# A change to a kernel

A Trainium2 kernel in Tile for eight cores. Each change is traced through the code before it is run; then its result is given, and at the end why.

## The reference

~~~python
import numpy as np
import jax
import jax.numpy as jnp
def _softmax(x, axis=-1):
    return jax.nn.softmax(x, axis=axis)
def _gelu(x):
    return jax.nn.gelu(x, approximate=True)
def _silu(x):
    return jax.nn.silu(x)
def _sigmoid(x):
    return jax.nn.sigmoid(x)
def _layernorm(x, axis=-1, eps=1e-05):
    m = jnp.mean(x, axis=axis, keepdims=True)
    v = jnp.var(x, axis=axis, keepdims=True)
    return (x - m) / jnp.sqrt(v + eps)
def _scatter_add(tgt, idx, src, axis=0):
    return tgt.at[idx].add(src)
def _segment_sum(src, seg, n):
    return jax.ops.segment_sum(src, seg, n)
kernel_name = 'mk_recurrent_d1_jaxref_r2_9a3359'
def setup_float32(seed: int=0):
    np.random.seed(seed)
    _w = jnp.asarray
    def _L0_attn_setup():
        import jax, jax.numpy as jnp
        import numpy as np
        D_MODEL = 512
        N_HEADS = 16
        D_K = D_MODEL // N_HEADS
        WINDOW = 256
        NEG_INF = -1e+30
        key = jax.random.key(0)
        ks = jax.random.split(key, 9)
        d = D_MODEL
        scale = 0.02
        return {'x': jax.random.normal(ks[0], (1, 1024, d), dtype=jnp.float32), 'Wq': jax.random.normal(ks[1], (d, d), dtype=jnp.float32) * scale, 'bq': jax.random.normal(ks[2], (d,), dtype=jnp.float32) * scale, 'Wk': jax.random.normal(ks[3], (d, d), dtype=jnp.float32) * scale, 'bk': jax.random.normal(ks[4], (d,), dtype=jnp.float32) * scale, 'Wv': jax.random.normal(ks[5], (d, d), dtype=jnp.float32) * scale, 'bv': jax.random.normal(ks[6], (d,), dtype=jnp.float32) * scale, 'Wo': jax.random.normal(ks[7], (d, d), dtype=jnp.float32) * scale, 'bo': jax.random.normal(ks[8], (d,), dtype=jnp.float32) * scale}
    _L0_attn_in = _L0_attn_setup()
    def _L0_ffn_setup():
        import jax, jax.numpy as jnp
        import numpy as np
        MAX_VAL = 100.0
        key = jax.random.key(0)
        k1, k2, k3 = jax.random.split(key, 3)
        B, S, D_IN, D_OUT = (4, 4096, 512, 512)
        x = jax.random.normal(k1, (B, S, D_IN), dtype=jnp.float32)
        weights = jax.random.normal(k2, (D_OUT, D_IN), dtype=jnp.float32)
        scale = jnp.ones((D_OUT,), dtype=jnp.float32)
        bias = jax.random.normal(k3, (D_OUT,), dtype=jnp.float32)
        return {'x': x, 'weights': weights, 'scale': scale, 'bias': bias}
    _L0_ffn_in = _L0_ffn_setup()
    _d = {'L0_attn_x': _L0_attn_in['x'], 'L0_attn_Wq': _L0_attn_in['Wq'], 'L0_attn_bq': _L0_attn_in['bq'], 'L0_attn_Wk': _L0_attn_in['Wk'], 'L0_attn_bk': _L0_attn_in['bk'], 'L0_attn_Wv': _L0_attn_in['Wv'], 'L0_attn_bv': _L0_attn_in['bv'], 'L0_attn_Wo': _L0_attn_in['Wo'], 'L0_attn_bo': _L0_attn_in['bo'], 'L0_ffn_weights': _L0_ffn_in['weights'], 'L0_ffn_scale': _L0_ffn_in['scale'], 'L0_ffn_bias': _L0_ffn_in['bias']}
    _x0 = _d['L0_attn_x']
    _d['L0_attn_x'] = jax.random.normal(jax.random.fold_in(jax.random.key(0), 1), (8, 1024, 512), dtype=_x0.dtype)
    del _x0
    return _d
def reference_float32(L0_attn_x, L0_attn_Wq, L0_attn_bq, L0_attn_Wk, L0_attn_bk, L0_attn_Wv, L0_attn_bv, L0_attn_Wo, L0_attn_bo, L0_ffn_weights, L0_ffn_scale, L0_ffn_bias):
    def _L0_attn_ref(x, Wq, bq, Wk, bk, Wv, bv, Wo, bo):
        import jax, jax.numpy as jnp
        import numpy as np
        D_MODEL = 512
        N_HEADS = 16
        D_K = D_MODEL // N_HEADS
        WINDOW = 256
        NEG_INF = -1e+30
        B, L, D = x.shape
        H, dk, W = (N_HEADS, D_K, WINDOW)
        def proj(Wm, bm):
            y = jnp.einsum('bld,ed->ble', x, Wm) + bm
            return y.reshape(B, L, H, dk).transpose(0, 2, 1, 3)
        q = proj(Wq, bq)
        k = proj(Wk, bk)
        v = proj(Wv, bv)
        scores = jnp.einsum('bhid,bhjd->bhij', q, k) / jnp.sqrt(jnp.asarray(dk, x.dtype))
        if W < L:
            im = jnp.arange(L) % W
            tile_mask = im[:, None] >= im[None, :]
            scores = jnp.where(tile_mask, scores, NEG_INF)
        probs = jax.nn.softmax(scores, axis=-1)
        attn = jnp.einsum('bhij,bhjd->bhid', probs, v)
        out = attn.transpose(0, 2, 1, 3).reshape(B, L, D)
        out = jnp.einsum('bld,ed->ble', out, Wo) + bo
        return out
    def _L0_ffn_ref(x, weights, scale, bias):
        import jax, jax.numpy as jnp
        import numpy as np
        MAX_VAL = 100.0
        w = (weights >= 0.0).astype(x.dtype) * 2.0 - 1.0
        y = jnp.einsum('bsi,oi->bso', x, w)
        y = y * scale + bias
        y = jnp.clip(y, -MAX_VAL, MAX_VAL)
        return y
    x = L0_attn_x
    xn = _layernorm(x, axis=-1)
    s = _L0_attn_ref(xn, L0_attn_Wq, L0_attn_bq, L0_attn_Wk, L0_attn_bk, L0_attn_Wv, L0_attn_bv, L0_attn_Wo, L0_attn_bo)
    g = _silu(_L0_ffn_ref(xn, L0_ffn_weights, L0_ffn_scale, L0_ffn_bias))
    x = x + s * g
    return x
_drawn_inputs = setup_float32
def setup_float32(seed=0):
    import zlib
    import numpy as np
    out = dict(_drawn_inputs(seed))
    spreads = {'L0_ffn_scale': (1.0, 0.2)}
    factors = {'L0_attn_bq': 22.212, 'L0_attn_bk': 64.0, 'L0_ffn_bias': 3.253}
    for name, (base, spread) in spreads.items():
        noise = np.random.default_rng([zlib.crc32(name.encode()), seed]).standard_normal(out[name].shape)
        drawn = base * np.exp(spread * noise) if base else spread * noise
        out[name] = jnp.asarray(drawn.astype(out[name].dtype))
    for name, factor in factors.items():
        out[name] = (out[name] * factor).astype(out[name].dtype)
    return out
def setup_inputs():
    return {k: jnp.asarray(v).astype(jnp.bfloat16) for k, v in setup_float32(0).items()}
def reference(**inputs):
    out = reference_float32(**{k: v.astype(jnp.float32) for k, v in inputs.items()})
    return jax.tree.map(lambda v: v.astype(jnp.bfloat16), out)
~~~

## The kernel

This version passes the check below.

~~~python
import numpy as np
import concourse.tile as tile
from concourse import mybir
from concourse.libnrt import PhysicalAddress, get_dma_mask_from_physical, logical_to_physical_core_id
BF = mybir.dt.bfloat16
F32 = mybir.dt.float32
ALU = mybir.AluOpType
ACT = mybir.ActivationFunctionType
SCALE = float(1.0 / np.sqrt(32.0))
POOL, SP = mybir.EngineType.Pool, mybir.EngineType.SP
def to_rank0(arm, rank=None):
    rank = arm.logical % 8 if rank is None else rank
    first = arm.logical - arm.logical % 8
    src = logical_to_physical_core_id(first + rank, arm.node_id_4, trn_type="TRN2")
    dst = logical_to_physical_core_id(first, arm.node_id_4, trn_type="TRN2")
    return PhysicalAddress.from_phys(dst), get_dma_mask_from_physical(src, dst)
def input_shard_spec():
    return {"L0_attn_x": (("core_a", "core_b", "hbm"), None, None)}
def kernel(tc, ins, outs):
    nc = tc.nc
    x = ins["L0_attn_x"]
    out = outs[0]
    Wq, Wk, Wv, Wo, Wf = "L0_attn_Wq", "L0_attn_Wk", "L0_attn_Wv", "L0_attn_Wo", "L0_ffn_weights"
    with (
        tc.sbuf_pool(name="const", bufs=1) as cp,
        tc.sbuf_pool(name="work", bufs=2) as wp,
        tc.psum_pool(name="ps_sc", bufs=3) as ps_sc,
        tc.psum_pool(name="ps_o", bufs=1) as ps_o,
        tc.psum_pool(name="ps_p", bufs=1) as ps_p,
    ):
        x_sb = cp.tile([128, 8, 512], BF, name="x_sb")
        xr = x[0].rearrange("(c b r) d -> c r b d", c=4, b=8, r=32)
        w_sb = {k: cp.tile([128, 4, 512], BF, name="w_" + k) for k in (Wq, Wk, Wv, Wf, Wo)}
        def load_x(b0, b1, engs):
            for c in range(4):
                engs[c % len(engs)].dma_start(x_sb[c * 32:(c + 1) * 32, b0:b1, :], xr[c][:, b0:b1, :])
        def load_w(key, eng, e0=0, e1=4):
            eng.dma_start(w_sb[key][:, e0:e1, :], ins[key][e0 * 128:e1 * 128, :].rearrange("(c p) d -> p c d", p=128))
        def load_row(key):
            t = cp.tile([128, 512], BF, name="r_" + key)
            nc.sync.dma_start(t[:], ins[key][None, :].broadcast_to([128, 512]))
            return t
        load_x(0, 2, (nc.sync, nc.scalar))
        load_w(Wk, nc.sync, 0, 1)
        load_w(Wq, nc.scalar, 0, 1)
        load_w(Wk, nc.sync, 1, 4)
        load_w(Wq, nc.scalar, 1, 4)
        load_w(Wv, nc.sync)
        load_x(2, 4, (nc.sync,))
        bv = load_row("L0_attn_bv")
        load_w(Wf, nc.sync)
        fb = load_row("L0_ffn_bias")
        load_w(Wo, nc.sync)
        load_x(4, 8, (nc.sync,))
        bo = load_row("L0_attn_bo")
        def load_col(key):
            t = cp.tile([128, 4], BF, name="c_" + key)
            nc.gpsimd.dma_start(t[:], ins[key].rearrange("(c p) -> p c", p=128), allow_slow_non_contiguous=True)
            return t
        ident = cp.tile([128, 128], BF, name="ident")
        nc.gpsimd.memset(ident[:], 1.0)
        nc.gpsimd.affine_select(out=ident[:], in_=ident[:], compare_op=ALU.is_equal, fill=0.0, base=0, pattern=[[-1, 128]], channel_multiplier=1)
        mhalf = cp.tile([128, 8], F32, name="mhalf")
        nc.gpsimd.memset(mhalf[:], -0.5)
        bkq = cp.tile([128, 4, 2], F32, name="bkq")
        bq = load_col("L0_attn_bq")
        bk = load_col("L0_attn_bk")
        sc_b = load_col("L0_ffn_scale")
        mask = cp.tile([128, 4, 32], BF, name="mask")
        def build_mask():
            nc.gpsimd.tensor_copy(bkq[:, :, 0], bk[:])
            nc.gpsimd.tensor_copy(bkq[:, :, 1], bq[:])
            nc.gpsimd.memset(mask[:], 1.0)
            for c in range(4):
                nc.gpsimd.affine_select(out=mask[c * 32:(c + 1) * 32], in_=mask[c * 32:(c + 1) * 32], compare_op=ALU.is_ge, fill=0.0,
                                        base=0, pattern=[[0, 4], [1, 32]], channel_multiplier=-1)
            nc.gpsimd.memset(V[:, :, :, 32:33], 1.0)
            nc.gpsimd.tensor_copy(scf[:], sc_b[:])
            nc.gpsimd.tensor_scalar(fbh[:], fb[:], 0.5, None, ALU.mult)
        maskf = mask[:].rearrange("p c r -> p (c r)")
        xn = cp.tile([128, 8, 512], BF, name="xn")
        xnT = cp.tile([128, 4, 1024], BF, name="xnT")
        WTqk = cp.tile([128, 2, 4, 512], BF, name="wT_qk")
        WT = {k: cp.tile([128, 4, 512], BF, name="wT_" + k) for k in (Wv, Wf, Wo)}
        WT[Wq] = WTqk[:, 0]
        WT[Wk] = WTqk[:, 1]
        KQT = [cp.tile([128, 2, 1024], BF, name=f"KQT{g}") for g in range(4)]
        KT = [t[:, 0] for t in KQT]
        QT = [t[:, 1] for t in KQT]
        V = cp.tile([128, 8, 16, 33], BF, name="V")
        G = cp.tile([128, 8, 512], BF, name="G")
        GB = cp.tile([128, 8, 512], BF, name="GB")
        attn = xn
        every = cp.tile([128, 8, 8, 512], BF, name="every")
        stats = cp.tile([128, 8, 6], F32, name="stats")
        mv = cp.tile([128, 8, 2], F32, name="mv")
        ve = cp.tile([128, 8], F32, name="ve")
        rstd = cp.tile([128, 8], F32, name="rstd")
        scf = cp.tile([128, 4], F32, name="scf")
        wbin = cp.tile([128, 4, 512], BF, name="wbin")
        fbh = cp.tile([128, 512], BF, name="fbh")
        def ptile(pool, shape, dt):
            if pool == "pp":
                return ps_p.tile(shape, dt, tag="pp", name="fill_pp")
            return ps_sc.tile(shape, dt, tag="sc", name="fill_sc")
        def copy(eng, dst, src):
            if eng == "A":
                nc.scalar.copy(dst, src)
            else:
                nc.vector.tensor_copy(dst, src)
        def add_col(eng, dst, src, col):
            if eng == "A":
                nc.scalar.activation(dst, src, ACT.Identity, bias=col)
            else:
                nc.vector.tensor_scalar(dst, src, col, None, ALU.add)
        def ln_bn(b):
            nc.vector.bn_stats(stats[:, b, :], x_sb[:, b, :])
        def ln_rstd(c):
            b0, b1 = 2 * c, 2 * c + 2
            for b in range(b0, b1):
                nc.vector.bn_aggr(mv[:, b, :], stats[:, b, :])
            nc.vector.tensor_scalar(ve[:, b0:b1], mv[:, b0:b1, 1], 1e-5, None, ALU.add)
            nc.gpsimd.tensor_tensor(rstd[:, b0:b1], ve[:, b0:b1], mhalf[:, b0:b1], ALU.pow)
        def ln_apply(c):
            for b in range(2 * c, 2 * c + 2):
                nc.vector.tensor_scalar(xn[:, b, :], x_sb[:, b, :], mv[:, b, 0:1], rstd[:, b:b + 1], ALU.subtract, ALU.mult)
        def warm(n):
            pt = ps_sc.tile([128, 128], BF, tag="sc", name="warm")
            for _ in range(n):
                nc.tensor.transpose(pt[:], ident[:], ident[:])
        def qk_T(ec, pool, eng):
            pt = ptile(pool, [128, 2, 4, 128], BF)
            for i, k in enumerate((Wq, Wk)):
                for dc in range(4):
                    nc.tensor.transpose(pt[:, i, dc, :], w_sb[k][:, ec, dc * 128:(dc + 1) * 128], ident[:])
            copy(eng, WTqk[:, :, :, ec * 128:(ec + 1) * 128], pt[:])
        def w_T(k, engs):
            pt = ptile("sc", [128, 4, 4, 128], BF)
            for ec in range(4):
                for dc in range(4):
                    nc.tensor.transpose(pt[:, ec, dc, :], w_sb[k][:, ec, dc * 128:(dc + 1) * 128], ident[:])
            for i in range(2):
                copy(engs[i], WT[k][:, :, i * 256:i * 256 + 256].rearrange("p d (e q) -> p e d q", e=2), pt[:, 2 * i:2 * i + 2])
        def x_T(c, pool, eng):
            pt = ptile(pool, [128, 4, 256], BF)
            for i in range(2):
                for dc in range(4):
                    nc.tensor.transpose(pt[:, dc, i * 128:(i + 1) * 128], xn[:, 2 * c + i, dc * 128:(dc + 1) * 128], ident[:])
            copy(eng, xnT[:, :, c * 256:(c + 1) * 256], pt[:])
        def proj_KQ(c, g, pool, split=False):
            t0 = c * 256
            ps = ptile(pool, [128, 2, 256], F32)
            for i, key in enumerate((Wk, Wq)):
                for dc in range(4):
                    nc.tensor.matmul(ps[:, i, :], WT[key][:, dc, g * 128:(g + 1) * 128], xnT[:, dc, t0:t0 + 256], start=dc == 0, stop=dc == 3, skip_group_check=True)
            if split:
                for i in range(2):
                    add_col("AD"[i], KQT[g][:, i, t0:t0 + 256], ps[:, i, :], bkq[:, g, i:i + 1])
            else:
                nc.vector.tensor_tensor(KQT[g][:, :, t0:t0 + 256], ps[:], bkq[:, g, :, None].broadcast_to([128, 2, 256]), ALU.add)
        def proj_V(b0, n, pool):
            ps = ptile(pool, [128, n, 512], F32)
            for i in range(n):
                for dc in range(4):
                    nc.tensor.matmul(ps[:, i, :], xnT[:, dc, (b0 + i) * 128:(b0 + i + 1) * 128], WT[Wv][:, dc, :], start=dc == 0, stop=dc == 3)
            for i in range(n):
                nc.vector.tensor_tensor(V[:, b0 + i, :, 0:32], ps[:, i, :].rearrange("p (h d) -> p h d", h=16), bv[:].rearrange("p (h d) -> p h d", h=16), ALU.add)
        gy = {}
        def proj_G(b, pool):
            ps = ptile(pool, [128, 512], F32)
            for dc in range(4):
                nc.tensor.matmul(ps[:], xnT[:, dc, b * 128:(b + 1) * 128], WT[Wf][:, dc, :], start=dc == 0, stop=dc == 3)
            y = wp.tile([128, 512], BF, name="gy")
            nc.vector.tensor_tensor(y[:], ps[:], fbh[:], ALU.add)
            gy[b] = wp.tile([128, 512], BF, name="gyc")
            nc.vector.tensor_scalar(gy[b][:], y[:], 50.0, -50.0, ALU.min, ALU.max)
        gth = {}
        def gate_a(b):
            gth[b] = wp.tile([128, 512], BF, name="gth")
            nc.scalar.activation(gth[b][:], gy[b][:], ACT.Tanh)
        def gate_b(b):
            nc.vector.scalar_tensor_tensor(G[:, b, :], gth[b][:], 1.0, gy[b][:], ALU.add, ALU.mult)
            t = wp.tile([128, 512], BF, name="gt")
            nc.gpsimd.tensor_tensor(t[:], G[:, b, :], bo[:], ALU.mult)
            nc.gpsimd.tensor_tensor(GB[:, b, :], t[:], x_sb[:, b, :], ALU.add)
        def scores(m, g, w):
            q0 = m * 256
            pairs = []
            for hp in range(2):
                sc = ps_sc.tile([128, 2, 512], F32, tag="sc", name="sc")
                pairs.append(sc)
            diag = w == m
            for k in range(2):
                kb = 2 * w + k
                qs = q0 + (128 if diag and k == 1 else 0)
                n = q0 + 256 - qs
                for h in range(4):
                    r = h * 32
                    nc.tensor.matmul(pairs[h // 2][:, h % 2, k * 256:k * 256 + n], KT[g][r:r + 32, kb * 128:(kb + 1) * 128],
                                     QT[g][r:r + 32, qs:qs + n], start=True, stop=True, skip_group_check=True)
            W = 384 if diag else 512
            pts = []
            for hp in range(2):
                pt = wp.tile([128, 2, 512], BF, name="pt", bufs=6)
                nc.scalar.activation(pt[:, :, 0:W], pairs[hp][:, :, 0:W], ACT.Exp, scale=SCALE)
                pts.append(pt)
            return pts
        def mask_diag(m, g, w, pts):
            if w != m:
                return
            for pt in pts:
                pv4 = pt[:].rearrange("p h (k c) -> p h k c", k=2)[:, :, :, 0:128]
                nc.vector.tensor_tensor(pv4, pv4, maskf[:, None, None, :].broadcast_to([128, 2, 2, 128]), ALU.mult)
        def pv(m, g, w, pts, o):
            diag = w == m
            for k in range(2):
                kb = 2 * w + k
                for qb in range(2):
                    if diag and k == 1 and qb == 0:
                        continue
                    col = k * 256 + (0 if diag and k == 1 else qb * 128)
                    for h in range(4):
                        nc.tensor.matmul(o[:, qb, h, :], pts[h // 2][:, h % 2, col:col + 128], V[:, kb, 4 * g + h, :],
                                         start=(w == 0 and k == 0 and qb == 0 and h == 0), stop=diag and k == qb, skip_group_check=True)
        def normalize(m, g, o):
            rc = wp.tile([128, 2, 4], F32, name="rc")
            nc.vector.reciprocal(rc[:], o[:, :, :, 32])
            nc.vector.tensor_tensor(attn[:, 2 * m:2 * m + 2, g * 128:(g + 1) * 128].rearrange("p q (h d) -> p q h d", h=4),
                                    o[:, :, :, 0:32], rc[:, :, :, None].broadcast_to([128, 2, 4, 32]), ALU.mult)
        mine = {}
        aTs = {}
        def attn_T(m, pool, eng):
            pt = ptile(pool, [128, 2, 4, 128], BF)
            for i in range(2):
                for ec in range(4):
                    nc.tensor.transpose(pt[:, i, ec, :], attn[:, 2 * m + i, ec * 128:(ec + 1) * 128], ident[:])
            aTs[m] = wp.tile([128, 2, 4, 128], BF, name="aT")
            copy(eng, aTs[m][:], pt[:])
        def proj_O(b, pool):
            ps = ptile(pool, [128, 512], F32)
            for ec in range(4):
                nc.tensor.matmul(ps[:], aTs[b // 2][:, b % 2, ec, :], WT[Wo][:, ec, :], start=ec == 0, stop=ec == 3)
            t1 = wp.tile([128, 512], BF, name="t1")
            nc.vector.tensor_tensor(t1[:], ps[:], G[:, b, :], ALU.mult)
            if b % 2 == 0:
                mine[b // 2] = wp.tile([128, 2, 512], BF, name="mine")
            nc.vector.tensor_tensor(mine[b // 2][:, b % 2, :], t1[:], GB[:, b, :], ALU.add)
            if b % 2 == 1:
                send(b // 2)
                store(b // 2)
        last = {}
        def last_T(g0, g1):
            pt = ptile("pp", [128, 2, g1 - g0, 128], BF)
            for i in range(2):
                for ec in range(g0, g1):
                    nc.tensor.transpose(pt[:, i, ec - g0, :], attn[:, 6 + i, ec * 128:(ec + 1) * 128], ident[:])
            if g0 == 0:
                last["aT"] = wp.tile([128, 2, 4, 128], BF, name="aT")
            nc.vector.tensor_copy(last["aT"][:, :, g0:g1, :], pt[:])
        def last_O(g0, g1):
            if g0 == 0:
                last["ps"] = ptile("sc", [128, 2, 512], F32)
            for i in range(2):
                for ec in range(g0, g1):
                    nc.tensor.matmul(last["ps"][:, i, :], last["aT"][:, i, ec, :], WT[Wo][:, ec, :], start=ec == 0, stop=ec == 3, skip_group_check=True)
        def last_out():
            ps = last["ps"]
            mine[3] = wp.tile([128, 2, 512], BF, name="mine")
            t1 = wp.tile([128, 512], BF, name="t1")
            nc.vector.tensor_tensor(t1[:], ps[:, 0, :], G[:, 6, :], ALU.mult)
            o7 = wp.tile([128, 512], BF, name="gt")
            nc.scalar.copy(o7[:], ps[:, 1, :])
            nc.vector.tensor_tensor(mine[3][:, 0, :], t1[:], GB[:, 6, :], ALU.add)
            send(3, 0)
            t2 = wp.tile([128, 512], BF, name="t1")
            nc.vector.tensor_tensor(t2[:], o7[:], G[:, 7, :], ALU.mult)
            nc.vector.tensor_tensor(mine[3][:, 1, :], t2[:], GB[:, 7, :], ALU.add)
            send(3, 1)
            store(3, 0)
            store(3, 1)
        orr = out.rearrange("n (c b r) d -> c r n b d", c=4, b=8, r=32)
        def prep_wf():
            nc.vector.tensor_scalar(wbin[:], w_sb[Wf][:], 0.0, 0.5, ALU.is_ge, ALU.subtract)
        def scale_wf(e0, e1):
            for ec in range(e0, e1):
                nc.scalar.activation(w_sb[Wf][:, ec, :], wbin[:, ec, :], ACT.Identity, scale=scf[:, ec:ec + 1])
        pre, post = {}, {}
        def P(n, f, *a):
            pre.setdefault(n, []).append((f, a))
        def S(n, f, *a):
            post.setdefault(n, []).append((f, a))
        P(0, proj_V, 0, 2, "sc")
        P(0, ln_apply, 1)
        P(0, x_T, 1, "pp", "D")
        S(0, proj_KQ, 0, 3, "pp")
        S(0, prep_wf)
        P(1, proj_KQ, 1, 0, "pp")
        S(1, proj_V, 2, 2, "sc")
        S(1, scale_wf, 0, 2)
        P(2, proj_KQ, 1, 1, "pp")
        S(2, scale_wf, 2, 4)
        S(2, w_T, Wo, "AD")
        S(2, ln_bn, 4)
        P(3, proj_KQ, 1, 2, "pp")
        S(3, ln_bn, 5)
        S(3, w_T, Wf, "AD")
        S(3, ln_rstd, 2)
        P(4, proj_KQ, 1, 3, "pp")
        S(4, attn_T, 0, "sc", "D")
        S(4, ln_apply, 2)
        P(5, proj_G, 0, "pp")
        S(5, ln_bn, 6)
        S(5, proj_G, 1, "sc")
        P(6, gate_a, 0)
        P(6, x_T, 2, "pp", "D")
        P(6, gate_b, 0)
        S(6, gate_a, 1)
        S(6, proj_O, 0, "sc")
        P(7, proj_KQ, 2, 0, "pp")
        P(7, gate_b, 1)
        S(7, ln_bn, 7)
        S(7, ln_rstd, 3)
        S(7, proj_O, 1, "sc")
        P(8, ln_apply, 3)
        P(8, proj_KQ, 2, 1, "pp")
        S(8, proj_V, 4, 2, "sc")
        P(9, x_T, 3, "pp", "D")
        S(9, proj_G, 2, "sc")
        P(10, proj_KQ, 2, 2, "pp")
        S(10, gate_a, 2)
        S(10, proj_G, 3, "sc")
        P(11, proj_KQ, 2, 3, "pp")
        S(11, gate_a, 3)
        S(11, gate_b, 2)
        S(12, gate_b, 3)
        P(13, attn_T, 1, "pp", "D")
        P(14, proj_O, 2, "pp")
        P(15, proj_O, 3, "pp")
        P(16, proj_KQ, 3, 0, "pp")
        P(17, proj_V, 6, 1, "pp")
        P(18, proj_V, 7, 1, "pp")
        P(19, proj_G, 4, "pp")
        S(20, gate_a, 4)
        P(20, proj_KQ, 3, 1, "pp")
        S(21, gate_b, 4)
        P(21, proj_G, 5, "pp")
        S(22, gate_a, 5)
        S(23, gate_b, 5)
        P(23, proj_KQ, 3, 2, "pp")
        P(25, attn_T, 2, "pp", "D")
        P(26, proj_O, 4, "pp")
        P(27, proj_KQ, 3, 3, "pp")
        P(28, proj_O, 5, "pp")
        P(30, proj_G, 6, "pp")
        S(30, gate_a, 6)
        P(32, gate_b, 6)
        P(33, proj_G, 7, "pp")
        S(33, gate_a, 7)
        P(35, gate_b, 7)
        P(38, last_T, 0, 3)
        P(39, last_O, 0, 3)
        waves = [(m, g, w) for m in range(4) for g in range(4) for w in range(m + 1)]
        otile = {}
        with (
            tc.collective(replica_groups=[list(range(8))], shared_outs=[every[:]], sems=5) as cc,
            tc.manual_schedule(engines={mybir.EngineType.PE, mybir.EngineType.DVE, mybir.EngineType.Activation}),
        ):
            def send(m, i=None):
                b0, nb = (2 * m, 2) if i is None else (2 * m + i, 1)
                src = mine[m][:, b0 - 2 * m:b0 - 2 * m + nb, :]
                for arm in tc.SwitchCoreId([POOL], n=256):
                    pa, mask = to_rank0(arm)
                    cc.remote_dma(every[:, arm.logical % 8, b0:b0 + nb, :], src, remote_sem=cc.sems[m if i is None else m + i],
                                  pid=pa.pnc, routing_id=pa.rid, dma_engine_mask=mask)
            def store(m, i=None):
                b0, nb = (2 * m, 2) if i is None else (2 * m + i, 1)
                sem = cc.sems[m if i is None else m + i]
                for arm in tc.SwitchCoreId([POOL, SP], n=256):
                    if arm.logical % 8:
                        continue
                    total = sum(to_rank0(arm, r)[1].bit_count() for r in range(8))
                    cc.wait_inc(sem, total, acquire=[every[:, :, b0:b0 + nb, :]])
                    for b in range(b0, b0 + nb):
                        for c in range(4):
                            nc.sync.dma_start(orr[c][:, :, b, :], every[c * 32:(c + 1) * 32, :, b, :])
            warm(16)
            qk_T(0, "sc", "A")
            ln_bn(0)
            ln_bn(1)
            ln_rstd(0)
            build_mask()
            warm(8)
            ln_apply(0)
            x_T(0, "pp", "D")
            qk_T(1, "sc", "A")
            proj_KQ(0, 0, "sc")
            ln_bn(2)
            proj_KQ(0, 1, "pp")
            qk_T(2, "sc", "A")
            ln_bn(3)
            ln_rstd(1)
            pts = {0: scores(*waves[0])}
            qk_T(3, "pp", "D")
            w_T(Wv, "DD")
            proj_KQ(0, 2, "pp")
            mask_diag(*waves[0], pts[0])
            for n, wv in enumerate(waves):
                m, g, w = wv
                if n + 1 < len(waves):
                    pts[n + 1] = scores(*waves[n + 1])
                for f, a in pre.get(n, []):
                    f(*a)
                if w == 0:
                    otile[g] = ps_o.tile([128, 2, 4, 33], F32, tag="o", name="o")
                pv(m, g, w, pts.pop(n), otile[g])
                if w == m:
                    normalize(m, g, otile[g])
                if n + 1 < len(waves):
                    mask_diag(*waves[n + 1], pts[n + 1])
                for f, a in post.get(n, []):
                    f(*a)
            last_T(3, 4)
            last_O(3, 4)
            last_out()
~~~

## The check

Each version is built for the chip and then run in the instruction-level simulator with its race detector on. The run must end, and the outputs must be finite and agree with the reference within bounds. A version can fail by a data race, a semaphore race, a deadlock, NaN or inf, wrong values, a read of memory that it has not written, or a refusal by the build. The simulator fills memory that was never written with NaN and refuses most reads of bytes that still belong to an earlier tile. Tile gives a tile its slot at its first write; tiles of one tag take their slots in the order in which the code first writes them, while other ready work may be reordered; a deadlock over slots is found when the kernel is built.

## Change 1, to the kernel above

~~~diff
--- before.py
+++ after.py
@@ -97,7 +97,7 @@
         ve = cp.tile([128, 8], F32, name="ve")
         rstd = cp.tile([128, 8], F32, name="rstd")
         scf = cp.tile([128, 4], F32, name="scf")
-        wbin = cp.tile([128, 4, 512], BF, name="wbin")
+        wbin = w_sb[Wf]
         fbh = cp.tile([128, 512], BF, name="fbh")
         def ptile(pool, shape, dt):
             if pool == "pp":
@@ -170,7 +170,7 @@
             ps = ptile(pool, [128, 512], F32)
             for dc in range(4):
                 nc.tensor.matmul(ps[:], xnT[:, dc, b * 128:(b + 1) * 128], WT[Wf][:, dc, :], start=dc == 0, stop=dc == 3)
-            y = wp.tile([128, 512], BF, name="gy")
+            y = wp.tile([128, 512], BF, name="gy", bufs=1)
             nc.vector.tensor_tensor(y[:], ps[:], fbh[:], ALU.add)
             gy[b] = wp.tile([128, 512], BF, name="gyc")
             nc.vector.tensor_scalar(gy[b][:], y[:], 50.0, -50.0, ALU.min, ALU.max)
@@ -183,101 +183,105 @@
             t = wp.tile([128, 512], BF, name="gt")
             nc.gpsimd.tensor_tensor(t[:], G[:, b, :], bo[:], ALU.mult)
             nc.gpsimd.tensor_tensor(GB[:, b, :], t[:], x_sb[:, b, :], ALU.add)
-        def scores(m, g, w):
-            q0 = m * 256
+        units = [[0, 1], [2, 3], [4, 5], [6], [7]]
+        def unit_waves(qbs):
+            if len(qbs) == 2:
+                m = qbs[0]
+                full = [[(2 * w, m, 2), (2 * w + 1, m, 2)] for w in range(m // 2)]
+                return full + [[(m, m, 2), (m + 1, m + 1, 1)]]
+            q = qbs[0]
+            return [[(kb, q, 1) for kb in range(0, 4)], [(kb, q, 1) for kb in range(4, q + 1)]]
+        waves = []
+        for u, qbs in enumerate(units):
+            for g in range(4):
+                ws = unit_waves(qbs)
+                for i, segs in enumerate(ws):
+                    waves.append((u, g, segs, i == 0, i == len(ws) - 1))
+        def width(segs):
+            return 128 * sum(n for _, _, n in segs)
+        def scores(u, g, segs, first, final):
             pairs = []
             for hp in range(2):
                 sc = ps_sc.tile([128, 2, 512], F32, tag="sc", name="sc")
                 pairs.append(sc)
-            diag = w == m
-            for k in range(2):
-                kb = 2 * w + k
-                qs = q0 + (128 if diag and k == 1 else 0)
-                n = q0 + 256 - qs
+            col = 0
+            for kb, q, n in segs:
                 for h in range(4):
                     r = h * 32
-                    nc.tensor.matmul(pairs[h // 2][:, h % 2, k * 256:k * 256 + n], KT[g][r:r + 32, kb * 128:(kb + 1) * 128],
-                                     QT[g][r:r + 32, qs:qs + n], start=True, stop=True, skip_group_check=True)
-            W = 384 if diag else 512
+                    nc.tensor.matmul(pairs[h // 2][:, h % 2, col:col + n * 128], KT[g][r:r + 32, kb * 128:(kb + 1) * 128],
+                                     QT[g][r:r + 32, q * 128:(q + n) * 128], start=True, stop=True, skip_group_check=True)
+                col += n * 128
             pts = []
             for hp in range(2):
                 pt = wp.tile([128, 2, 512], BF, name="pt", bufs=6)
-                nc.scalar.activation(pt[:, :, 0:W], pairs[hp][:, :, 0:W], ACT.Exp, scale=SCALE)
+                nc.scalar.activation(pt[:, :, 0:col], pairs[hp][:, :, 0:col], ACT.Exp, scale=SCALE)
                 pts.append(pt)
             return pts
-        def mask_diag(m, g, w, pts):
-            if w != m:
+        def mask_diag(u, g, segs, first, final, pts):
+            if not final:
                 return
             for pt in pts:
-                pv4 = pt[:].rearrange("p h (k c) -> p h k c", k=2)[:, :, :, 0:128]
-                nc.vector.tensor_tensor(pv4, pv4, maskf[:, None, None, :].broadcast_to([128, 2, 2, 128]), ALU.mult)
-        def pv(m, g, w, pts, o):
-            diag = w == m
-            for k in range(2):
-                kb = 2 * w + k
-                for qb in range(2):
-                    if diag and k == 1 and qb == 0:
-                        continue
-                    col = k * 256 + (0 if diag and k == 1 else qb * 128)
+                if len(units[u]) == 2:
+                    pv4 = pt[:].rearrange("p h (k c) -> p h k c", k=2)[:, :, :, 0:128]
+                    nc.vector.tensor_tensor(pv4, pv4, maskf[:, None, None, :].broadcast_to([128, 2, 2, 128]), ALU.mult)
+                else:
+                    c1 = width(segs)
+                    pv3 = pt[:, :, c1 - 128:c1]
+                    nc.vector.tensor_tensor(pv3, pv3, maskf[:, None, :].broadcast_to([128, 2, 128]), ALU.mult)
+        def pv(u, g, segs, first, final, pts, o):
+            col = 0
+            for si, (kb, q, n) in enumerate(segs):
+                for j in range(n):
                     for h in range(4):
-                        nc.tensor.matmul(o[:, qb, h, :], pts[h // 2][:, h % 2, col:col + 128], V[:, kb, 4 * g + h, :],
-                                         start=(w == 0 and k == 0 and qb == 0 and h == 0), stop=diag and k == qb, skip_group_check=True)
-        def normalize(m, g, o):
+                        nc.tensor.matmul(o[:, q + j - units[u][0], h, :], pts[h // 2][:, h % 2, col:col + 128], V[:, kb, 4 * g + h, :],
+                                         start=first and si == 0 and j == 0 and h == 0, stop=final and kb == q + j, skip_group_check=True)
+                    col += 128
+        def normalize(u, g, o):
+            nb, b0 = len(units[u]), units[u][0]
             rc = wp.tile([128, 2, 4], F32, name="rc")
-            nc.vector.reciprocal(rc[:], o[:, :, :, 32])
-            nc.vector.tensor_tensor(attn[:, 2 * m:2 * m + 2, g * 128:(g + 1) * 128].rearrange("p q (h d) -> p q h d", h=4),
-                                    o[:, :, :, 0:32], rc[:, :, :, None].broadcast_to([128, 2, 4, 32]), ALU.mult)
+            nc.vector.reciprocal(rc[:, 0:nb], o[:, 0:nb, :, 32])
+            nc.vector.tensor_tensor(attn[:, b0:b0 + nb, g * 128:(g + 1) * 128].rearrange("p q (h d) -> p q h d", h=4),
+                                    o[:, 0:nb, :, 0:32], rc[:, 0:nb, :, None].broadcast_to([128, nb, 4, 32]), ALU.mult)
         mine = {}
         aTs = {}
-        def attn_T(m, pool, eng):
-            pt = ptile(pool, [128, 2, 4, 128], BF)
-            for i in range(2):
+        def attn_T(b0, nb, pool, eng):
+            pt = ptile(pool, [128, nb, 4, 128], BF)
+            for i in range(nb):
                 for ec in range(4):
-                    nc.tensor.transpose(pt[:, i, ec, :], attn[:, 2 * m + i, ec * 128:(ec + 1) * 128], ident[:])
-            aTs[m] = wp.tile([128, 2, 4, 128], BF, name="aT")
-            copy(eng, aTs[m][:], pt[:])
+                    nc.tensor.transpose(pt[:, i, ec, :], attn[:, b0 + i, ec * 128:(ec + 1) * 128], ident[:])
+            aT = wp.tile([128, 2, 4, 128], BF, name="aT")
+            copy(eng, aT[:, 0:nb], pt[:])
+            for i in range(nb):
+                aTs[b0 + i] = aT[:, i]
         def proj_O(b, pool):
             ps = ptile(pool, [128, 512], F32)
             for ec in range(4):
-                nc.tensor.matmul(ps[:], aTs[b // 2][:, b % 2, ec, :], WT[Wo][:, ec, :], start=ec == 0, stop=ec == 3)
+                nc.tensor.matmul(ps[:], aTs[b][:, ec, :], WT[Wo][:, ec, :], start=ec == 0, stop=ec == 3)
+            finish(b, ps)
+        def finish(b, ps):
+            u = [b in qbs for qbs in units].index(True)
+            b0, nb = units[u][0], len(units[u])
             t1 = wp.tile([128, 512], BF, name="t1")
             nc.vector.tensor_tensor(t1[:], ps[:], G[:, b, :], ALU.mult)
-            if b % 2 == 0:
-                mine[b // 2] = wp.tile([128, 2, 512], BF, name="mine")
-            nc.vector.tensor_tensor(mine[b // 2][:, b % 2, :], t1[:], GB[:, b, :], ALU.add)
-            if b % 2 == 1:
-                send(b // 2)
-                store(b // 2)
+            if b == b0:
+                mine[u] = wp.tile([128, nb, 512], BF, name=f"mine{nb}")
+            nc.vector.tensor_tensor(mine[u][:, b - b0, :], t1[:], GB[:, b, :], ALU.add)
+            if b == units[u][-1]:
+                send(u)
+                store(u)
         last = {}
         def last_T(g0, g1):
-            pt = ptile("pp", [128, 2, g1 - g0, 128], BF)
-            for i in range(2):
-                for ec in range(g0, g1):
-                    nc.tensor.transpose(pt[:, i, ec - g0, :], attn[:, 6 + i, ec * 128:(ec + 1) * 128], ident[:])
+            pt = ptile("pp", [128, g1 - g0, 128], BF)
+            for ec in range(g0, g1):
+                nc.tensor.transpose(pt[:, ec - g0, :], attn[:, 7, ec * 128:(ec + 1) * 128], ident[:])
             if g0 == 0:
-                last["aT"] = wp.tile([128, 2, 4, 128], BF, name="aT")
-            nc.vector.tensor_copy(last["aT"][:, :, g0:g1, :], pt[:])
+                last["aT"] = wp.tile([128, 4, 128], BF, name="aTl")
+            nc.vector.tensor_copy(last["aT"][:, g0:g1, :], pt[:])
         def last_O(g0, g1):
             if g0 == 0:
-                last["ps"] = ptile("sc", [128, 2, 512], F32)
-            for i in range(2):
-                for ec in range(g0, g1):
-                    nc.tensor.matmul(last["ps"][:, i, :], last["aT"][:, i, ec, :], WT[Wo][:, ec, :], start=ec == 0, stop=ec == 3, skip_group_check=True)
-        def last_out():
-            ps = last["ps"]
-            mine[3] = wp.tile([128, 2, 512], BF, name="mine")
-            t1 = wp.tile([128, 512], BF, name="t1")
-            nc.vector.tensor_tensor(t1[:], ps[:, 0, :], G[:, 6, :], ALU.mult)
-            o7 = wp.tile([128, 512], BF, name="gt")
-            nc.scalar.copy(o7[:], ps[:, 1, :])
-            nc.vector.tensor_tensor(mine[3][:, 0, :], t1[:], GB[:, 6, :], ALU.add)
-            send(3, 0)
-            t2 = wp.tile([128, 512], BF, name="t1")
-            nc.vector.tensor_tensor(t2[:], o7[:], G[:, 7, :], ALU.mult)
-            nc.vector.tensor_tensor(mine[3][:, 1, :], t2[:], GB[:, 7, :], ALU.add)
-            send(3, 1)
-            store(3, 0)
-            store(3, 1)
+                last["ps"] = ptile("sc", [128, 512], F32)
+            for ec in range(g0, g1):
+                nc.tensor.matmul(last["ps"][:], last["aT"][:, ec, :], WT[Wo][:, ec, :], start=ec == 0, stop=ec == 3, skip_group_check=True)
         orr = out.rearrange("n (c b r) d -> c r n b d", c=4, b=8, r=32)
         def prep_wf():
             nc.vector.tensor_scalar(wbin[:], w_sb[Wf][:], 0.0, 0.5, ALU.is_ge, ALU.subtract)
@@ -306,7 +310,7 @@
         S(3, w_T, Wf, "AD")
         S(3, ln_rstd, 2)
         P(4, proj_KQ, 1, 3, "pp")
-        S(4, attn_T, 0, "sc", "D")
+        S(4, attn_T, 0, 2, "sc", "D")
         S(4, ln_apply, 2)
         P(5, proj_G, 0, "pp")
         S(5, ln_bn, 6)
@@ -333,7 +337,7 @@
         S(11, gate_a, 3)
         S(11, gate_b, 2)
         S(12, gate_b, 3)
-        P(13, attn_T, 1, "pp", "D")
+        P(13, attn_T, 2, 2, "pp", "D")
         P(14, proj_O, 2, "pp")
         P(15, proj_O, 3, "pp")
         P(16, proj_KQ, 3, 0, "pp")
@@ -347,39 +351,38 @@
         S(22, gate_a, 5)
         S(23, gate_b, 5)
         P(23, proj_KQ, 3, 2, "pp")
-        P(25, attn_T, 2, "pp", "D")
+        P(25, attn_T, 4, 2, "pp", "D")
         P(26, proj_O, 4, "pp")
         P(27, proj_KQ, 3, 3, "pp")
         P(28, proj_O, 5, "pp")
-        P(30, proj_G, 6, "pp")
-        S(30, gate_a, 6)
-        P(32, gate_b, 6)
-        P(33, proj_G, 7, "pp")
-        S(33, gate_a, 7)
-        P(35, gate_b, 7)
+        P(29, proj_G, 6, "pp")
+        S(29, gate_a, 6)
+        P(31, gate_b, 6)
+        P(31, proj_G, 7, "pp")
+        S(31, gate_a, 7)
+        P(33, gate_b, 7)
+        P(33, attn_T, 6, 1, "pp", "D")
+        P(35, proj_O, 6, "pp")
         P(38, last_T, 0, 3)
-        P(39, last_O, 0, 3)
-        waves = [(m, g, w) for m in range(4) for g in range(4) for w in range(m + 1)]
+        S(38, last_O, 0, 3)
         otile = {}
         with (
             tc.collective(replica_groups=[list(range(8))], shared_outs=[every[:]], sems=5) as cc,
             tc.manual_schedule(engines={mybir.EngineType.PE, mybir.EngineType.DVE, mybir.EngineType.Activation}),
         ):
-            def send(m, i=None):
-                b0, nb = (2 * m, 2) if i is None else (2 * m + i, 1)
-                src = mine[m][:, b0 - 2 * m:b0 - 2 * m + nb, :]
+            def send(u):
+                b0, nb = units[u][0], len(units[u])
                 for arm in tc.SwitchCoreId([POOL], n=256):
                     pa, mask = to_rank0(arm)
-                    cc.remote_dma(every[:, arm.logical % 8, b0:b0 + nb, :], src, remote_sem=cc.sems[m if i is None else m + i],
+                    cc.remote_dma(every[:, arm.logical % 8, b0:b0 + nb, :], mine[u][:], remote_sem=cc.sems[u],
                                   pid=pa.pnc, routing_id=pa.rid, dma_engine_mask=mask)
-            def store(m, i=None):
-                b0, nb = (2 * m, 2) if i is None else (2 * m + i, 1)
-                sem = cc.sems[m if i is None else m + i]
+            def store(u):
+                b0, nb = units[u][0], len(units[u])
                 for arm in tc.SwitchCoreId([POOL, SP], n=256):
                     if arm.logical % 8:
                         continue
                     total = sum(to_rank0(arm, r)[1].bit_count() for r in range(8))
-                    cc.wait_inc(sem, total, acquire=[every[:, :, b0:b0 + nb, :]])
+                    cc.wait_inc(cc.sems[u], total, acquire=[every[:, :, b0:b0 + nb, :]])
                     for b in range(b0, b0 + nb):
                         for c in range(4):
                             nc.sync.dma_start(orr[c][:, :, b, :], every[c * 32:(c + 1) * 32, :, b, :])
@@ -405,20 +408,20 @@
             proj_KQ(0, 2, "pp")
             mask_diag(*waves[0], pts[0])
             for n, wv in enumerate(waves):
-                m, g, w = wv
+                u, g, segs, first, final = wv
                 if n + 1 < len(waves):
                     pts[n + 1] = scores(*waves[n + 1])
                 for f, a in pre.get(n, []):
                     f(*a)
-                if w == 0:
+                if first:
                     otile[g] = ps_o.tile([128, 2, 4, 33], F32, tag="o", name="o")
-                pv(m, g, w, pts.pop(n), otile[g])
-                if w == m:
-                    normalize(m, g, otile[g])
+                pv(*wv, pts.pop(n), otile[g])
+                if final:
+                    normalize(u, g, otile[g])
                 if n + 1 < len(waves):
                     mask_diag(*waves[n + 1], pts[n + 1])
                 for f, a in post.get(n, []):
                     f(*a)
             last_T(3, 4)
             last_O(3, 4)
-            last_out()
+            finish(7, last["ps"])
~~~

### Trace

1. The hunks in order.
   - `wbin = w_sb[Wf]`: the separate 4 KiB tile goes; `prep_wf` now works in place, and so does `scale_wf`.
   - `y` gets `bufs=1` under tag `gy`.
   - `units`, `unit_waves` and `waves`: row blocks 6 and 7 become separate units. `scores`, `mask_diag`, `pv` run over segments (key block, query block, count), `normalize` over the unit's blocks.
   - `attn_T(b0, nb, ...)`, `aTs` keyed by block; `proj_O` calls `finish`; tags `mine2`, `mine1`, `aTl` are new.
   - `last_T`/`last_O` handle block 7 only; `last_out` is gone.
   - Schedule entries from 29 on move; `attn_T` calls change arguments.
   - `send`/`store` go by unit, semaphores `cc.sems[0..4]`.
   - The main loop unpacks five fields, and `finish(7, last["ps"])` ends the kernel.

2. `wbin` in place. `nc.vector.tensor_scalar(wbin[:], w_sb[Wf][:], 0.0, 0.5, ALU.is_ge, ALU.subtract)` has identical input and output patterns, so every element is read at the address where it is written. The 2-port hazard described by the Trainium skill's VectorE page concerns partial overlap with a shift; with shift 0 each port writes its own half. `scale_wf` reads `wbin[:, ec, :]` and writes `w_sb[Wf][:, ec, :]`, also the same element. Does another reader need the raw weights? Only `w_T(Wf)` at post 3 reads `w_sb[Wf]`, after post 1 and 2 scaled all four chunks. Closed.

3. `gy` with one slot. `y` is written by the add and read by the next clip, both on VectorE, in the written order. The next `y` comes in the next `proj_G`, after that clip. No wait runs backwards. Tag `gyc` keeps two slots: gy[0], gy[1] are read by gate_a and gate_b; gy[2] is first written at post 9, after gate_b(1) at pre 7. Closed.

4. Wave list. Unit 0: 1 wave per g, so n=0..3. Unit 1: w=0 then the diagonal, 2 per g, n=4..11. Unit 2: qbs [4,5], m=4, range(2) plus the diagonal, 3 per g, n=12..23. Unit 3: two waves per g, n=24..31. Unit 4: two per g, n=32..39. The total is 40, the same as 4+8+12+16 before; the last n is 39.

5. Segment shapes. In unit 1's full wave, `(0,2,2)` puts columns 0:256 and `(1,2,2)` 256:512, each `n * 128` = 256. The diagonal is `(2,2,2)` at 0:256 and `(3,3,1)` at 256:384, col=384. Unit 3: 4 segments of 128 give 512, then (4,6),(5,6),(6,6) give 384. Unit 4: 512, then kb 4..7 give 512. Every score half-tile is [128,2,512] F32, 2 banks; each `h % 2` takes one bank. Within a bank the segments occupy disjoint columns, each with start=True, stop=True, so nothing accumulates and a cleared bit loses no sum.

6. Row tiles and banks. Heads h=0..3 start at partitions 0,32,64,96, hence different row tiles; h=0 goes to pairs[0] half 0, h=1 to half 1, h=2 and h=3 to pairs[1]. Each is a different bank. Segment 2's h=0 writes the same bank as segment 1's h=0 with the same row tile. No two row tiles share a bank within a tile. Holds.

7. Mask. Two-block diagonal: the view `(k c)` with k=2 takes columns 0:128 and 256:384: (kb=m, query m) and (m+1, m+1), both diagonal. For unit 3 c1=384, last segment (6,6) at 256:384; unit 4 c1=512, (7,7) at 384:512. `maskf[:, None, :].broadcast_to([128, 2, 128])` matches `pt[:, :, c1-128:c1]`. Does the reference mask mean causal blocks? With the c,b,r layout, a block holds r in a 32-row range of each quarter b..., position mod 256 is 32b+r, so key block after query block is fully masked and block 0 to q-1 fully open. Unit 3's skip of kb=7 and unit 4's 0..7 match.

8. `pv`. For unit 2, index `q + j - units[u][0]` gives 0 or 1. Start is true only at first, si=0, j=0, h=0: clears the bank's bits. o is [128,2,4,33] F32 = 1056 bytes, one bank. The other heads find the bits clear and overwrite, as the PSUM page allows for disjoint columns. For a unit of one wave (unit 0), first and final both hold; qb=1 first written at si=0, j=1 without start, overwriting. For units 3 and 4 only index 0 is used; `normalize` reads `o[:, 0:nb]` with nb=1, so unwritten halves are unread. `rc[:, 0:nb]` is likewise written before reading. Column counter: full wave 0,128,256,384; diagonal 0,128 then 256 for (m+1,m+1). Matches `scores`.

9. Producers against waves. `scores(n+1)` is issued before `pre[n]`. Unit 3 g=0 is n=24, scores issued at n=23 before pre 23; needs QT[0] block 6: `proj_KQ(3,0)` at pre 16. g=1 is n=26, scores at n=25; `proj_KQ(3,1)` pre 20. g=2, n=28, issued at 27; pre 23. g=3, n=30, scores at n=29 needs pre 27. The projection computes blocks 6 and 7 together. Unit 2 g=3, n=21, is covered by pre 11 of c=2. V block 6: pre 17, block 7 pre 18. Closed.

10. `attn = xn` aliasing. normalize of unit 3 g=3 at n=31 writes attn block 6. `x_T(3)` read xn at pre 9. `xn` block 7 likewise. `attn_T(6,1)` at pre 33 comes after n=31's normalize. `attn_T(4,2)` at pre 25 follows unit 2's end at n=23; `attn_T(2,2)` pre 13 follows n=11; `attn_T(0,2)` post 4 follows n=3. last_T(0,3) at pre 38: waves 32..37 complete g=0,1,2, with g=2 normalized at n=37. last_T(3,4) after n=39. Good.

11. Gate timing. proj_G(6) pre 29, gate_a post 29, gate_b pre 31, proj_G(7) pre 31 after it in list order, gate_a(7) post 31, gate_b(7) pre 33. The pre-31 list: P(31, gate_b, 6) first. proj_O(6) at pre 35 reads G, GB block 6: written at 31. finish(7) reads block 7, written at 33. Tags `gth`, `gyc`, `gt` all rotate with releases already issued. `gt` now only in gate_b, consumed on Pool. `t1` allocation is sequential on VectorE.

12. PSUM slots. Banks: ps_sc 3 tiles × 2 = 6, ps_o 1, ps_p 1: 8. `last_O(0,3)` at post 38 takes an "sc" slot and holds it until `finish(7)`. At post 38, scores(39) was issued before; its two tiles were allocated at n=38's start. Slots: scores(39) pair hold 2 and last["ps"] the third; scores(38)'s exps are done already. After 38 no further scores are issued (n+1=40). So no cycle. last["ps"] is [128,512] F32, one bank. Its accumulation is open between post 38 and the end, but nothing shares its bank. `pp` use: attn_T(6,1) is 1 KiB BF; last_T 3×128 BF. Fits a bank.

13. Order in post 38: `last_T(0,3)` in pre 38 writes last["aT"] ec 0..2, then last_O reads. last_T(3,4) then writes ec 3, a disjoint slice, and the final matmul uses stop ec==3.

14. `aT` lifetime: units 0..3 use four allocations over two slots. aTs[0] is read by proj_O 0,1 at post 6, 7; the third allocation at 25 and fourth at 33 follow proj_O(2..5). `aT[:, i]` is a view, indexed `aTs[b][:, ec, :]`: [128,128]. Fine.

15. `mine` tags: mine2 has 3 allocations over two slots. The third, at pre 26, waits for send(0)'s DMA to finish; that is not dependent on later VectorE work. mine1: two allocations, two slots. `mine[u][:]` shape [128,nb,512] matches `every[:, r, b0:b0+nb, :]`.

16. Semaphores. Unit u uses sems[u], 0..4, each with one send per core and one wait of total. Previously unit 3 used sems[3] and sems[4] too, so the five are unchanged. Rank 0's wait needs only the other cores' sends, which do not depend on that wait. send(3) and store(3) now precede send(4) in Pool order: store(3) waits on Pool at rank 0 for all cores' unit 3 sends, then send(4) follows. Other ranks skip store. Rank 0's own send(3) precedes its wait. Pool gates at 33 precede store(3) in program order. No cycle.

17. Space. `wbin` removes 4 KiB and `gy` 1 KiB; `aTl` adds 2×1 KiB, `mine1` 2×1 KiB; a net fall of 1 KiB. Two-block `mine2` equals the old `mine`. Not a worry.

18. `finish(7, ps)`: `ps[:]` [128,512] times G, one PSUM input, BF output, then GB. b==b0 allocates mine[4], and send(4), store(4) run. `send` is defined before the loops call it. `unit_waves` is called at definition, before use, with `units` present.

19. Forecast: no fault found. The riskiest access is the held `last["ps"]` slot against the score tiles; it closes since `scores` is guarded by `n + 1 < len(waves)`, so none are requested after it. The in-place binarization closes by identical patterns.

Verdict before the run: it passes the check (chance of passing: 89 in 100).

### Result

The version passed the check.

## Why change 1 passed

A near version gave wrong values:

~~~text
AssertionError: relative error 1.248154e+00 > 2e-2
assert 1.2481539330792817 < 0.02
~~~

From that version to this one:

~~~diff
--- before.py
+++ after.py
@@ -364,5 +364,5 @@
         P(33, attn_T, 6, 1, "pp", "D")
         P(35, proj_O, 6, "pp")
-        P(37, last_T, 0, 3)
+        P(38, last_T, 0, 3)
         S(38, last_O, 0, 3)
         otile = {}
~~~

The place where it could most easily break is the early transpose of block 7, `P(38, last_T, 0, 3)`, which reads `attn[:, 7, 0:384]`, the columns of g 0, 1 and 2. Change 1 regroups the waves, so unit 4 has two waves per g: g=2 occupies n=36 and n=37, and its `normalize` runs in trip 37, after `pre.get(n, [])` and after `pv`. An entry in pre 38 therefore follows that write.

The near version differs in one line, `P(37, last_T, 0, 3)`. There the transposes of trip 37 come before the trip's `pv` and `normalize`. Because `attn = xn`, columns 256:384 of block 7 still hold the layernormed input, which is written and finite. Tile keeps the code order of the read and the later write, so there is no race, no NaN and no unwritten read. The projection of block 7 is simply wrong, which fits the relative error of 1.248 against 0.02.

The deciding rule comes from the code: pre entries run before their own wave's `normalize`. In the kernel before the change, g=2 of the last unit ended at n=35, so pre 37 would have been late enough there (not run).

On a chip. No chip run of this version is shown, and a pass in the simulator leaves that open.

The trace in hindsight. The forecast was right. Step 10 decided it: "with g=2 normalized at n=37", so pre 38 follows it; step 19 ranked the `last["ps"]` slot as riskier.

Step 16 is false at "store(3) waits on Pool at rank 0": `cc.wait_inc` by default executes nothing and holds no engine; this core's later reads and writes of its `acquire` range wait. It is also false at "needs only the other cores' sends": `total` sums r over `range(8)`, rank 0 included.

Step 14 is false at "third allocation at 25 and fourth at 33 follow proj_O(2..5)": the third, at pre 25, precedes proj_O(4) at pre 26 and proj_O(5) at pre 28, which read it. The slot reuse still holds, since the third follows proj_O(0) and proj_O(1).

The pass settles the doubts over slots and in-place binarization in the simulator.

To carry over. When waves are regrouped, recompute the trip in which each group's `normalize` runs and check that every scheduled reader, here `last_T`, sits in that trip's post slot or in a later trip; where the destination is the same tile as older finite data, as with `attn = xn`, an early read yields finite wrong values rather than an unwritten-read error.
